# A change to a kernel

A Trainium2 kernel in raw Bass. Each change is traced through the code before it is run; then its result is given, and at the end why.

## The inputs

From the reference program:

~~~python
kernel_name = 'mk_conv_seq_d2_conv_nchw512_r4_27cdda'
~~~

The reference program's inputs, by name, type and shape:

~~~text
x: float32 [4, 128, 16, 16]
L0_conv_w_qkv: float32 [384, 128, 1, 1]
L0_conv_w_dw: float32 [384, 1, 5, 5]
L0_conv_w_pw: float32 [384, 8, 1, 1]
L0_conv_w_proj: float32 [128, 256, 1, 1]
L1_conv_W_theta: float32 [64, 128]
L1_conv_b_theta: float32 [64]
L1_conv_W_phi: float32 [64, 128]
L1_conv_b_phi: float32 [64]
L1_conv_W_fuse: float32 [128, 128]
L1_conv_b_fuse: float32 [128]
~~~

## The kernel

This version passes the check below.

~~~python
from contextlib import ExitStack
import numpy as np
import concourse.bass as bass
from concourse import mybir
F32 = mybir.dt.float32
ALU = mybir.AluOpType
ACT = mybir.ActivationFunctionType
AX_X = mybir.AxisListType.X
P = 128
B, C, H, W = 4, 128, 16, 16
N = H * W
E = 8
HEADS = 16
KINDS = 3
GROUPS = HEADS * KINDS
TAPS = 5
HP, WP = H // 2, W // 2
PR, PCOL = HP + 2, WP + 2
ROW = B * PCOL
PLANE = PR * ROW
WIN = 3
SLOT = HP * ROW
KROWS = WIN * 4 * E
NPIX = B * HP * WP
D = 64
EPS = 1e-15
WARM = 4
Q, K, V = 0, 1, 2
ORDER = (K, Q, V)
CHUNKS = {K: (0, 1, 2, 4), Q: (0, 2, 4), V: (0, 2, 4)}
TLEN = GROUPS * TAPS * TAPS
TPAD = TAPS + 1
TSPAN = TPAD + TLEN
TROW = TSPAN + TAPS * TAPS
TFILL = -(-2 * E * TROW // P)
def shape_constants():
    p = np.arange(P)[:, None]
    m = np.arange(P)[None, :]
    same0 = p % HEADS == m % HEADS
    same1 = p // E == m // E
    cross = p // E == m % HEADS
    gather = p == m % 32 // E * 32 + m // 32 * E + m % E
    pick0 = (p % 32 < HEADS) & (p % HEADS == m % HEADS)
    pick1 = (p % 2 == 0) & (p % 32 // 2 == m // E)
    u, py, px = p // 32, p // 16 % 2, p // 8 % 2
    valid = []
    for v in range(WIN):
        for aa, bb in ((0, 0), (0, 1), (1, 0), (1, 1)):
            dy = 2 * u + py - (1 - aa)
            dx = 2 * v + px - (1 - bb)
            valid.append((dy >= 0) & (dy < TAPS) & (dx >= 0) & (dx < TAPS))
    total = (p % E == m[:, :32] % E) & (p // 32 == m[:, :32] // E)
    parts = [same0, same1, pick0, pick1, cross, gather, total, *valid]
    return np.concatenate([np.asarray(a, np.float32) for a in parts], axis=1)
def conv_attention_kernel(nc, x, w_qkv, w_dw, w_pw, w_proj, w_theta, b_theta, w_phi, b_phi,
                          w_fuse, b_fuse, const_in, out):
    with ExitStack() as ctx:
        def sb(name, *shape):
            return ctx.enter_context(nc.sbuf_tensor(name, list(shape), F32))
        def sem(name):
            return ctx.enter_context(nc.semaphore(name))
        xs = sb("xs", P, B, N)
        wqkv_n = sb("wqkv_n", P, KINDS, C)
        wpw_n = sb("wpw_n", P, KINDS, E)
        wproj_n = sb("wproj_n", P, 2 * P)
        wfuse_n = sb("wfuse_n", P, C)
        wth_n = sb("wth_n", D, C)
        wph_n = sb("wph_n", D, C)
        bth = sb("bth", D, 1)
        bph = sb("bph", D, 1)
        bfu = sb("bfu", P, 1)
        bth_s = sb("bth_s", D, 1)
        ident = sb("ident", P, P)
        consts = sb("consts", P, 6 * P + 32 + 4 * WIN)
        same = [consts[:, 0:P], consts[:, P:2 * P]]
        pick = consts[:, 2 * P:4 * P].rearrange("p (a m) -> p a m", a=2)
        pick_b = sb("pick_b", P, B, 2, P)
        cross, gather = consts[:, 4 * P:5 * P], consts[:, 5 * P:6 * P]
        total = consts[:, 6 * P:6 * P + 32]
        valid = consts[0:KROWS, 6 * P + 32:6 * P + 32 + 4 * WIN]
        warm = sb("warm", P, N)
        wqkv_t = sb("wqkv_t", P, KINDS, P)
        wpw_r = sb("wpw_r", P, KINDS, WIN * 4, E)
        wpw_t = sb("wpw_t", KROWS, GROUPS * E)
        wproj_t = sb("wproj_t", P, 2, P)
        wfuse_t = sb("wfuse_t", P, C)
        wth_t = sb("wth_t", P, D)
        wph_t = sb("wph_t", P, D)
        taps = sb("taps", KROWS, TSPAN)
        wsel = sb("wsel", KROWS, GROUPS, 4 * WIN)
        wconv = sb("wconv", KROWS, KINDS, HEADS, 4 * WIN, E)
        planes = sb("planes", P, KINDS, 4, PLANE)
        slots = sb("slots", KROWS, KINDS, HEADS, SLOT)
        rq = [sb(f"rq{a}", P, B, N) for a in range(2)]
        kt0 = sb("kt0", P, B, 2, P)
        vt0 = sb("vt0", P, B, 2, P)
        conv = sb("conv", P, KINDS, 4, NPIX)
        kt1 = sb("kt1", P, 2, 4, P)
        vt1 = sb("vt1", P, 2, 4, P)
        vk = [sb(f"vk{a}", P, B, P) for a in range(2)]
        ks = [sb(f"ks{a}", P, B, 32) for a in range(2)]
        m2 = [sb(f"m2{a}", P, B, P) for a in range(2)]
        ksum0 = sb("ksum0", P, B)
        ksum1 = sb("ksum1", P, 4, B)
        k_copy = sb("k_copy", P, N)
        den = [sb(f"den{a}", P, N) for a in range(2)]
        rden = [sb(f"rden{a}", P, N) for a in range(2)]
        qs = [sb(f"qs{a}", P, B, N) for a in range(2)]
        x1 = sb("x1", P, B, N)
        theta = sb("theta", D, B, N)
        phi = sb("phi", D, B, N)
        gf = sb("gf", P, B, 2, C)
        nmx = sb("nmx", P, B, 2)
        rs = sb("rs", P, B, 2)
        rrs = sb("rrs", P, B, 2)
        kn, vn = qs[1], x1
        spare = planes[:, :, :, :].rearrange("p k a l -> p (k a l)")
        pr = spare[:, 0:2 * B * N].rearrange("p (b q n) -> p b q n", b=B, q=2)
        pt = spare[:, 2 * B * N:4 * B * N].rearrange("p (b k n) -> p b k n", b=B, k=2)
        pn = conv[:, :, :, :].rearrange("p k r n -> p (k r n)")[:, 0:2 * B * N].rearrange(
            "p (b q n) -> p b q n", b=B, q=2)
        ys = kt0[:, :, :, :].rearrange("p b t c -> p b (t c)")
        bank = [ctx.enter_context(nc.psum_tensor(f"bank{i}", [P, 512], F32)) for i in range(8)]
        taps_d = nc.dram_tensor("taps_d", [P * TFILL], F32, kind="Internal").ap()
        planes_d = [nc.dram_tensor(f"planes_d{k}", [4, P, PLANE], F32, kind="Internal").ap()
                    for k in range(KINDS)]
        ld_wqkv, ld_x, ld_const = sem("ld_wqkv"), sem("ld_x"), sem("ld_const")
        ld_wpw, ld_wproj, ld_wl1, ld_bias = sem("ld_wpw"), sem("ld_wproj"), sem("ld_wl1"), sem("ld_bias")
        taps_cleared, taps_in_dram, ld_taps = sem("taps_cleared"), sem("taps_in_dram"), sem("ld_taps")
        planes_in_dram = [sem(f"planes_in_dram{k}") for k in range(KINDS)]
        ld_slots = {(k, r): sem(f"ld_slots{k}{r}") for k in ORDER for r in CHUNKS[k][:-1]}
        stored = sem("stored")
        border_zero, warm_set, ident_set = sem("border_zero"), sem("warm_set"), sem("ident_set")
        pick_zero, pick_set = sem("pick_zero"), sem("pick_set")
        wconv_pool, wconv_dve, wsel_done = sem("wconv_pool"), sem("wconv_dve"), sem("wsel_done")
        wt_mm, wt_out = sem("wt_mm"), sem("wt_out")
        wpw_copied = sem("wpw_copied")
        wpw_mm, wpw_out = sem("wpw_mm"), sem("wpw_out")
        wpr_mm, wpr_out = sem("wpr_mm"), sem("wpr_out")
        wl1_mm, wl1_out = sem("wl1_mm"), sem("wl1_out")
        nat_mm, nat_act, nat_dve = sem("nat_mm"), sem("nat_act"), sem("nat_dve")
        rq0_act, rq0_dve = sem("rq0_act"), sem("rq0_dve")
        kn_act, kn_dve, vn_act, vn_dve = sem("kn_act"), sem("kn_dve"), sem("vn_act"), sem("vn_dve")
        kt0_mm, vt0_mm, kt0_out = sem("kt0_mm"), sem("vt0_mm"), sem("kt0_out")
        vt0_dve, vt0_act = sem("vt0_dve"), sem("vt0_act")
        vk_mm = [sem(f"vk_mm{a}") for a in range(2)]
        vk_out = [sem(f"vk_out{a}") for a in range(2)]
        den_mm = [sem(f"den_mm{a}") for a in range(2)]
        den_out = [sem(f"den_out{a}") for a in range(2)]
        rden_out = [sem(f"rden_out{a}") for a in range(2)]
        m2_mm = [sem(f"m2_mm{a}") for a in range(2)]
        m2_out = [sem(f"m2_out{a}") for a in range(2)]
        m2_last_out = sem("m2_last_out")
        bc_mm = [sem(f"bc_mm{a}") for a in range(2)]
        qs_out = [sem(f"qs_out{a}") for a in range(2)]
        conv_mm, conv_act, conv_dve = sem("conv_mm"), sem("conv_act"), sem("conv_dve")
        tr_k_mm, tr_v_mm, kt1_out = sem("tr_k_mm"), sem("tr_v_mm"), sem("kt1_out")
        vt1_act, vt1_dve = sem("vt1_act"), sem("vt1_dve")
        natq_mm, rq1_act, rq1_dve = sem("natq_mm"), sem("rq1_act"), sem("rq1_dve")
        proj_mm, x1_out, tot_mm = sem("proj_mm"), sem("x1_out"), sem("tot_mm")
        ks0_sum, ks1_sum, ks_out = sem("ks0_sum"), sem("ks1_sum"), [sem(f"ks_out{a}") for a in range(2)]
        tf_mm, tp_out, gf_out = sem("tf_mm"), sem("tp_out"), sem("gf_out")
        bias_scaled, f_mm, nmx_out, exp_out = sem("bias_scaled"), sem("f_mm"), sem("nmx_out"), sem("exp_out")
        rrs_out, pn_out = sem("rrs_out"), sem("pn_out")
        pt_mm, pt_out = sem("pt_mm"), [sem(f"pt_out{b}") for b in range(B)]
        y_mm, y_out = sem("y_mm"), sem("y_out")
        def parity(t, py, px, order="y b x"):
            v = t[:, :, :].rearrange(f"c b (y p x q) -> c p q {order}", p=2, q=2, y=HP, x=WP)
            return v[:, py, px]
        def split(i, order="y b x"):
            return bank[i][:, :].rearrange(f"c (q {order}) -> c q {order}", q=2, b=B, y=HP, x=WP)
        def conv_weights(kind, heads):
            sel = wsel[:, :, :].rearrange("p (h k) w -> p k h w", k=KINDS)[:, kind, heads]
            pw = wpw_t[:, :].rearrange("p (h k o) -> p k h o", k=KINDS, o=E)[:, kind, heads]
            shape = [KROWS, heads.stop - heads.start, 4 * WIN, E]
            return (wconv[:, kind, heads], sel.unsqueeze(3).broadcast_to(shape),
                    pw.unsqueeze(2).broadcast_to(shape))
        def plane_rows(kind, py):
            v = planes[:, kind, 2 * py:2 * py + 2, ROW:PLANE - ROW]
            return v.rearrange("c q (m x) -> c q m x", x=PCOL)[:, :, :, 1:1 + WP]
        def plane_bank(kind, py):
            return bank[NAT[kind][py]][:, :].rearrange("c (q m x) -> c q m x", q=2, x=WP)
        NAT = {K: (4, 5), Q: (0, 3), V: (6, 7)}
        CONV = {K: (0, 3), Q: (1, 2), V: (0, 3)}
        DEN, SUMS, TR = 5, (6, 7), {K: (5, 6), V: (4, 7)}
        SPREAD, VK, M2 = ((4, 7), (1, 2)), ((4, 4), (1, 2)), ((6, 7), (4, 7))
        NATQ = (4, 7)
        FIRST, SECOND = (0, 3, 5, 6), (1, 2, 4, 7)
        def conv_out(kind, half):
            return conv[:, kind, 2 * half:2 * half + 2, :].rearrange("p r n -> p (r n)")
        def tokens(t, pair):
            return t[:, 2 * pair:2 * pair + 2].rearrange("p b t c -> p (b t c)")
        def by_phase(t, pair):
            return t[:, pair].rearrange("p a (h e) -> p h a e", e=E)
        def unbordered(t, py):
            return t[:, :, :].rearrange("c b (p m x) -> c p m b x", p=2, x=WP)[:, py]
        def nat_bank(kind, py):
            return bank[NAT[kind][py]][:, :].rearrange("c (m b x) -> c m b x", b=B, x=WP)
        def v_by_token(pair):
            return (tokens(vt0, pair).rearrange("p (t h e) -> p t e h", e=E, h=HEADS),
                    bank[6 + pair][:, :].rearrange("p (t e h) -> p t e h", e=E, h=HEADS))
        def m2_half(a, pair):
            return (m2[a][:, 2 * pair:2 * pair + 2, :].rearrange("p b c -> p (b c)"), bank[M2[a][pair]][:, 0:2 * P])
        def tr_bank(i):
            return bank[i][:, :].rearrange("p (h a e) -> p h a e", a=4, e=E)
        block = ctx.enter_context(nc.Block())
        @block.sync
        def _(sp):
            sp.dma_start(wqkv_n[:, :, :], w_qkv.rearrange("(n p) c u v -> p n (c u v)", p=P)).then_inc(ld_wqkv, 16)
            sp.wait_ge(warm_set, 1)
            sp.dma_start(taps_d.rearrange("(p t) -> p t", p=P), warm[:, 0:TFILL]).then_inc(taps_cleared, 16)
            sp.dma_start(wpw_n[:, :, :], w_pw.rearrange("(n p) c u v -> p n (c u v)", p=P)).then_inc(ld_wpw, 16)
            sp.wait_ge(taps_cleared, 16)
            for px in range(2):
                rows = taps_d[px * E * TROW:(px + 1) * E * TROW].rearrange("(c t) -> c t", c=E)
                sp.dma_start(rows[:, TPAD - px:TPAD - px + TLEN].rearrange("c (g t) -> g c t", t=TAPS * TAPS),
                             w_dw.rearrange("(g c) o u v -> g c (o u v)", c=E)).then_inc(taps_in_dram, 16)
            sp.dma_start(wproj_n[:, :], w_proj.rearrange("o c u v -> o (c u v)")).then_inc(ld_wproj, 16)
            sp.dma_start(wfuse_n[:, :], w_fuse).then_inc(ld_wl1, 16)
            sp.dma_start(wth_n[:, :], w_theta).then_inc(ld_wl1, 16)
            sp.dma_start(wph_n[:, :], w_phi).then_inc(ld_wl1, 16)
            sp.dma_start(bth[:, :], b_theta.rearrange("(p o) -> p o", o=1)).then_inc(ld_bias, 16)
            sp.dma_start(bph[:, :], b_phi.rearrange("(p o) -> p o", o=1)).then_inc(ld_bias, 16)
            sp.dma_start(bfu[:, :], b_fuse.rearrange("(p o) -> p o", o=1)).then_inc(ld_bias, 16)
            sp.wait_ge(taps_in_dram, 32)
            src = bass.AP(taps_d.tensor, taps_d.offset, [[TAPS, 2 * WIN], [TROW, 2 * E], [1, TSPAN]])
            sp.dma_start(taps[:, :], src).then_inc(ld_taps, 16)
            def planes_out(i):
                sp.wait_ge(nat_act, i + 1)
                sp.wait_ge(nat_dve, i + 1)
                sp.dma_start(planes_d[ORDER[i]].rearrange("a p l -> p a l"),
                             planes[:, ORDER[i], :, :]).then_inc(planes_in_dram[ORDER[i]], 16)
            def slots_in(kind, n):
                first, end = CHUNKS[kind][n:n + 2]
                heads = slice(4 * first, 4 * end)
                sp.wait_ge(planes_in_dram[kind], 16)
                src = planes_d[kind].rearrange("a (c g) l -> (a c) g l", c=E)
                for u in range(WIN):
                    sp.dma_start(slots[32 * u:32 * (u + 1), kind, heads, :],
                                 src[:, heads, u * ROW:u * ROW + SLOT]).then_inc(ld_slots[kind, first], 16)
            sp.wait_ge(border_zero, 2)
            planes_out(0)
            planes_out(1)
            slots_in(K, 0)
            slots_in(K, 1)
            slots_in(K, 2)
            slots_in(Q, 0)
            planes_out(2)
            slots_in(Q, 1)
            slots_in(V, 0)
            slots_in(V, 1)
            for b in range(B):
                sp.wait_ge(y_out, b + 1)
                sp.dma_start(out[b].rearrange("c h w -> c (h w)"), ys[:, b, :]).then_inc(stored, 16)
            sp.wait_ge(stored, 16 * B)
        @block.gpsimd
        def _(pool):
            nc.gpsimd.memset(ident[:, :], 0.0).then_inc(ident_set, 1)
            pool.wait_ge(ident_set, 1)
            nc.gpsimd.affine_select(out=ident[:, :], in_=ident[:, :], compare_op=ALU.not_equal, fill=1.0,
                                    base=0, pattern=[[-1, P]], channel_multiplier=1).then_inc(ident_set, 1)
            pool.dma_start(consts[:, :], const_in).then_inc(ld_const, 16)
            allp = planes[:, :, :, :].rearrange("c k a l -> c (k a) l")
            rows = allp.rearrange("c a (r l) -> c a r l", r=PR)
            nc.gpsimd.memset(rows[:, :, 0:PR:PR - 1, :], 0.0).then_inc(border_zero, 1)
            cols = allp[:, :, ROW:PLANE - ROW].rearrange("c a (m x) -> c a m x", x=PCOL)
            nc.gpsimd.memset(cols[:, :, :, 0:PCOL:PCOL - 1], 0.0).then_inc(border_zero, 1)
            nc.gpsimd.memset(pick_b[:, :, :, :], 0.0).then_inc(pick_zero, 1)
            pool.wait_ge(ld_const, 16)
            pool.wait_ge(pick_zero, 1)
            for b in range(B):
                rows = slice(32 * b, 32 * (b + 1))
                if b:
                    pool.wait_ge(pick_set, b)
                nc.gpsimd.tensor_copy(pick_b[rows, b], pick[rows]).then_inc(pick_set, 1)
            pool.wait_ge(ld_taps, 16)
            for aa in range(2):
                at = TAPS * aa
                src = taps[:, at:at + TLEN].rearrange("p (g t) -> p g t", t=TAPS * TAPS)[:, :, 0:2 * WIN]
                src = src.rearrange("p g (v b) -> p g v b", b=2)
                m = valid.rearrange("p (v a b) -> p a v b", a=2, b=2)[:, aa].unsqueeze(1).broadcast_to([KROWS, GROUPS, WIN, 2])
                dst = wsel[:, :, :].rearrange("p g (v a b) -> p a g v b", a=2, b=2)[:, aa]
                nc.gpsimd.tensor_tensor(dst, src, m, ALU.mult).then_inc(wsel_done, 1)
            pool.wait_ge(pick_set, B)
            pool.wait_ge(wsel_done, 2)
            pool.wait_ge(wpw_out, 1)
            for kind in (Q, V):
                nc.gpsimd.tensor_tensor(*conv_weights(kind, slice(0, HEADS)), ALU.mult).then_inc(wconv_pool, 1)
        @block.scalar
        def _(act):
            act.dma_start(xs[:, :, :], x.rearrange("b c h w -> c b (h w)")).then_inc(ld_x, 16)
            act.wait_ge(ld_wpw, 16)
            nc.scalar.activation(wpw_r[:, :, :, :], wpw_n[:, :, :].unsqueeze(2).broadcast_to([P, KINDS, WIN * 4, E]),
                                 ACT.Copy).then_inc(wpw_copied, 1)
            def plain_key_sums(images):
                act.wait_ge(kn_act, 1)
                act.wait_ge(kn_dve, 1)
                for b in images:
                    if b:
                        act.wait_ge(ks0_sum, b)
                    nc.scalar.activation(k_copy[:, :], kn[:, b, :], ACT.Copy, accum_out=ksum0[:, b:b + 1]).then_inc(ks0_sum, 1)
            for i, kind in enumerate(ORDER):
                act.wait_ge(nat_mm, 2 * i + 1)
                nc.scalar.activation(plane_rows(kind, 0), plane_bank(kind, 0), ACT.Copy).then_inc(nat_act, 1)
                if kind == K:
                    nc.scalar.activation(unbordered(kn, 0), nat_bank(K, 0), ACT.Relu).then_inc(kn_act, 1)
                if kind == Q:
                    for px in range(2):
                        nc.scalar.activation(parity(rq[0], 0, px), split(NAT[Q][0])[:, px], ACT.Relu).then_inc(rq0_act, 1)
                    plain_key_sums((0, 1))
                if kind == V:
                    nc.scalar.activation(unbordered(vn, 0), nat_bank(V, 0), ACT.Copy).then_inc(vn_act, 1)
                    plain_key_sums((2, 3))
            for pair in range(2):
                act.wait_ge(kt0_mm, pair + 1)
                nc.scalar.activation(tokens(kt0, pair), bank[4 + pair][:, :], ACT.Copy).then_inc(kt0_out, 1)
            act.wait_ge(vt0_mm, 2)
            nc.scalar.activation(*v_by_token(1), ACT.Copy).then_inc(vt0_act, 1)
            act.wait_ge(wpr_mm, 1)
            nc.scalar.activation(wproj_t[:, :, :].rearrange("p a c -> p (a c)"), bank[1][:, 0:2 * P], ACT.Copy).then_inc(wpr_out, 1)
            act.wait_ge(wl1_mm, 1)
            nc.scalar.activation(wfuse_t[:, :], bank[2][:, 0:C], ACT.Copy).then_inc(wl1_out, 1)
            nc.scalar.activation(wth_t[:, :], bank[2][:, C:C + D], ACT.Copy).then_inc(wl1_out, 1)
            nc.scalar.activation(wph_t[:, :], bank[2][:, C + D:C + 2 * D], ACT.Copy).then_inc(wl1_out, 1)
            for pair in range(2):
                act.wait_ge(m2_mm[0], pair + 1)
                nc.scalar.activation(*m2_half(0, pair), ACT.Copy).then_inc(m2_out[0], 1)
            for i, kind in enumerate(ORDER):
                act.wait_ge(conv_mm, 2 * i + 1)
                nc.scalar.activation(conv_out(kind, 0), bank[CONV[kind][0]][:, :],
                                     ACT.Relu if kind == K else ACT.Copy).then_inc(conv_act, 1)
                if kind == Q:
                    for pair in range(2):
                        act.wait_ge(tr_k_mm, pair + 1)
                        nc.scalar.activation(by_phase(kt1, pair), tr_bank(TR[K][pair]), ACT.Copy).then_inc(kt1_out, 1)
                    act.wait_ge(natq_mm, 1)
                    for bb in range(2):
                        nc.scalar.activation(parity(rq[1], 1, 1 - bb, "b y x"), split(NATQ[0], "b y x")[:, bb],
                                             ACT.Relu).then_inc(rq1_act, 1)
            act.wait_ge(tr_v_mm, 1)
            nc.scalar.activation(by_phase(vt1, 0), tr_bank(TR[V][0]), ACT.Copy).then_inc(vt1_act, 1)
            act.wait_ge(m2_mm[1], 1)
            nc.scalar.activation(*m2_half(1, 0), ACT.Copy).then_inc(m2_out[1], 1)
            act.wait_ge(ld_bias, 48)
            act.wait_ge(bias_scaled, 1)
            def theta_phi(b):
                act.wait_ge(tf_mm, b + 1)
                src = bank[SECOND[b]]
                nc.scalar.activation(theta[:, b, :], src[0:D, 0:N], ACT.Identity, bias=bth_s[:, 0:1],
                                     scale=D ** -0.5).then_inc(tp_out, 1)
                nc.scalar.activation(phi[:, b, :], src[D:2 * D, 0:N], ACT.Identity, bias=bph[:, 0:1]).then_inc(tp_out, 1)
            def values(b):
                nc.scalar.activation(gf[:, b].rearrange("p k c -> p (k c)"), bank[SECOND[b]][:, N:2 * N],
                                     ACT.Copy).then_inc(gf_out, 1)
            def exponentials(b):
                act.wait_ge(nmx_out, b + 1)
                for qc in range(2):
                    nc.scalar.activation(pr[:, b, qc, :], bank[FIRST[b]][:, qc * N:(qc + 1) * N], ACT.Exp,
                                         bias=nmx[:, b, qc:qc + 1],
                                         accum_out=rs[:, b, qc:qc + 1]).then_inc(exp_out, 1)
            def transposed(b):
                act.wait_ge(pt_mm, b + 1)
                nc.scalar.activation(pt[:, b].rearrange("p k n -> p (k n)"), bank[SECOND[b]][:, :], ACT.Copy).then_inc(pt_out[b], 1)
            for step, b in ((theta_phi, 0), (values, 0), (theta_phi, 1), (values, 1), (theta_phi, 2), (exponentials, 0),
                            (values, 2), (theta_phi, 3), (exponentials, 1), (values, 3), (exponentials, 2), (transposed, 1),
                            (exponentials, 3), (transposed, 3)):
                step(b)
        @block.vector
        def _(dve):
            nc.vector.memset(warm[:, :], 0.0).then_inc(warm_set, 1)
            dve.wait_ge(wt_mm, 1)
            src = bank[1][:, 0:KINDS * P].rearrange("c (h k e) -> c k e h", k=KINDS, e=E)
            for kind in ORDER:
                nc.vector.tensor_copy(wqkv_t[:, kind].rearrange("c (e h) -> c e h", e=E), src[:, kind]).then_inc(wt_out, 1)
            for i, kind in enumerate(ORDER):
                dve.wait_ge(nat_mm, 2 * i + 2)
                nc.vector.tensor_copy(plane_rows(kind, 1), plane_bank(kind, 1)).then_inc(nat_dve, 1)
                if kind == K:
                    nc.vector.tensor_scalar_max(unbordered(kn, 1), nat_bank(K, 1), 0.0).then_inc(kn_dve, 1)
                if kind == Q:
                    for px in range(2):
                        nc.vector.tensor_scalar_max(parity(rq[0], 1, px), split(NAT[Q][1])[:, px], 0.0).then_inc(rq0_dve, 1)
                    dve.wait_ge(wpw_mm, 1)
                    nc.vector.tensor_copy(wpw_t[:, :], bank[2][0:KROWS, 0:GROUPS * E]).then_inc(wpw_out, 1)
                if kind == V:
                    nc.vector.tensor_copy(unbordered(vn, 1), nat_bank(V, 1)).then_inc(vn_dve, 1)
            dve.wait_ge(wsel_done, 2)
            dve.wait_ge(wpw_out, 1)
            nc.vector.tensor_tensor(*conv_weights(K, slice(0, 8)), ALU.mult).then_inc(wconv_dve, 1)
            def attend_sums(a, n):
                dve.wait_ge(vk_mm[a], n + 1)
                if a == 0:
                    shape = [P, B * E, HEADS // 4, 4]
                    for b in range(B):
                        src = bank[VK[0][0]][:, 32 * b:32 * (b + 1)].rearrange("p (e m) -> p e m", m=4)
                        shape = [P, E, HEADS // 4, 4]
                        nc.vector.tensor_tensor(vk[0][:, b, :].rearrange("p (e j m) -> p e j m", j=HEADS // 4, m=4),
                                                src.unsqueeze(2).broadcast_to(shape),
                                                cross.rearrange("p (e j m) -> p e j m", j=HEADS // 4, m=4),
                                                ALU.mult).then_inc(vk_out[0], 1)
                else:
                    shape = [P, 2, HEADS // 4, 32]
                    src = bank[VK[1][n]][:, 0:64].rearrange("p (b m) -> p b m", m=32)
                    nc.vector.tensor_tensor(vk[1][:, n::2, :].rearrange("p b (j m) -> p b j m", m=32),
                                            src.unsqueeze(2).broadcast_to(shape),
                                            same[1].rearrange("p (j m) -> p j m", m=32).unsqueeze(1).broadcast_to(shape),
                                            ALU.mult).then_inc(vk_out[1], 1)
            def key_sums(a, sums):
                shape = [P, B, 2, HEADS] if a == 0 else [P, B, HEADS, 2]
                if a == 0:
                    mask = same[0][:, 0:32].rearrange("p (t h) -> p t h", t=2)
                    dst = ks[0][:, :, :].rearrange("p b (t h) -> p b t h", t=2)
                else:
                    mask = same[1].rearrange("p (h e) -> p h e", e=E)[:, :, 0:2]
                    dst = ks[1][:, :, :].rearrange("p b (h t) -> p b h t", t=2)
                nc.vector.tensor_tensor(dst, sums.unsqueeze(2).unsqueeze(3).broadcast_to(shape),
                                        mask.unsqueeze(1).broadcast_to(shape), ALU.mult).then_inc(ks_out[a], 1)
            def reciprocals(a):
                dve.wait_ge(den_mm[a], 1)
                nc.vector.tensor_scalar_add(den[a][:, :], bank[DEN][:, 0:N], EPS).then_inc(den_out[a], 1)
                dve.wait_ge(den_out[a], 1)
                nc.vector.reciprocal(rden[a][:, :], den[a][:, :]).then_inc(rden_out[a], 1)
            def scale_q(a, pair):
                dve.wait_ge(bc_mm[a], pair + 1)
                o = qs[a][:, 2 * pair:2 * pair + 2, :].rearrange("p b n -> p (b n)")
                q = rq[a][:, 2 * pair:2 * pair + 2, :].rearrange("p b n -> p (b n)")
                nc.vector.tensor_tensor(o, bank[SPREAD[a][pair]][:, :], q, ALU.mult).then_inc(qs_out[a], 1)
            def conv_last_rounds(i):
                kind = ORDER[i]
                dve.wait_ge(conv_mm, 2 * i + 2)
                if kind == K:
                    nc.vector.tensor_scalar_max(conv_out(kind, 1), bank[CONV[kind][1]][:, :], 0.0).then_inc(conv_dve, 1)
                else:
                    nc.vector.tensor_copy(conv_out(kind, 1), bank[CONV[kind][1]][:, :]).then_inc(conv_dve, 1)
            dve.wait_ge(ks0_sum, B)
            key_sums(0, ksum0[:, :])
            dve.wait_ge(vt0_mm, 1)
            nc.vector.tensor_copy(*v_by_token(0)).then_inc(vt0_dve, 1)
            reciprocals(0)
            attend_sums(0, 0)
            nc.vector.tensor_tensor(*conv_weights(K, slice(8, HEADS)), ALU.mult).then_inc(wconv_dve, 1)
            conv_last_rounds(0)
            for half in range(2):
                dve.wait_ge((conv_act, conv_dve)[half], 1)
                src = conv[:, K, 2 * half:2 * half + 2, :].rearrange("p r (b n) -> p r b n", b=B)
                nc.vector.tensor_reduce(ksum1[:, 2 * half:2 * half + 2, :], src, AX_X, ALU.add).then_inc(ks1_sum, 1)
            scale_q(0, 0)
            scale_q(0, 1)
            conv_last_rounds(1)
            dve.wait_ge(tot_mm, 1)
            key_sums(1, bank[6][:, 0:B])
            dve.wait_ge(natq_mm, 2)
            for bb in range(2):
                nc.vector.tensor_scalar_max(parity(rq[1], 0, 1 - bb, "b y x"), split(NATQ[1], "b y x")[:, bb],
                                            0.0).then_inc(rq1_dve, 1)
            reciprocals(1)
            conv_last_rounds(2)
            scale_q(1, 0)
            scale_q(1, 1)
            dve.wait_ge(tr_v_mm, 2)
            nc.vector.tensor_copy(by_phase(vt1, 1), tr_bank(TR[V][1])).then_inc(vt1_dve, 1)
            attend_sums(1, 0)
            attend_sums(1, 1)
            dve.wait_ge(m2_mm[1], 2)
            nc.vector.tensor_copy(*m2_half(1, 1)).then_inc(m2_last_out, 1)
            def first_layer(b):
                dve.wait_ge(proj_mm, b + 1)
                nc.vector.tensor_tensor(x1[:, b, :], bank[FIRST[b]][:, 0:N], xs[:, b, :], ALU.add).then_inc(x1_out, 1)
            def maxima(b):
                dve.wait_ge(f_mm, b + 1)
                nc.vector.tensor_reduce(nmx[:, b, :], bank[FIRST[b]][:, :].rearrange("p (q n) -> p q n", q=2),
                                        AX_X, ALU.max, negate=True).then_inc(nmx_out, 1)
            def normalize(b):
                dve.wait_ge(exp_out, 2 * b + 2)
                nc.vector.reciprocal(rrs[:, b, :], rs[:, b, :]).then_inc(rrs_out, 1)
                dve.wait_ge(rrs_out, b + 1)
                for qc in range(2):
                    nc.vector.tensor_scalar_mul(pn[:, b, qc, :], pr[:, b, qc, :], rrs[:, b, qc:qc + 1]).then_inc(pn_out, 1)
            def transposed(b):
                dve.wait_ge(pt_mm, b + 1)
                nc.vector.tensor_copy(pt[:, b].rearrange("p k n -> p (k n)"), bank[SECOND[b]][:, :]).then_inc(pt_out[b], 1)
            def result(b):
                dve.wait_ge(y_mm, b + 1)
                nc.vector.scalar_tensor_tensor(ys[:, b, :], bank[FIRST[b]][:, 0:N], bfu[:, 0:1], x1[:, b, :],
                                               ALU.add, ALU.add).then_inc(y_out, 1)
            dve.wait_ge(ld_bias, 48)
            nc.vector.tensor_scalar_mul(bth_s[:, :], bth[:, :], D ** -0.5).then_inc(bias_scaled, 1)
            for step, b in ((first_layer, 0), (first_layer, 1), (first_layer, 2), (first_layer, 3), (maxima, 0),
                            (maxima, 1), (normalize, 0), (maxima, 2), (transposed, 0), (normalize, 1), (maxima, 3),
                            (normalize, 2), (result, 0), (transposed, 2), (normalize, 3),
                            (result, 1), (result, 2), (result, 3)):
                step(b)
        @block.tensor
        def _(pe):
            pe.wait_ge(warm_set, 1)
            for _ in range(WARM):
                nc.tensor.matmul(bank[3][:, 0:N], warm[:, 0:P], warm[:, :], start=True, stop=True)
            pe.wait_ge(ld_wqkv, 16)
            pe.wait_ge(ident_set, 2)
            for n in range(KINDS):
                last = nc.tensor.transpose(bank[1][:, n * P:(n + 1) * P], wqkv_n[:, n, :], ident[:, :])
            last.then_inc(wt_mm, 1)
            pe.wait_ge(ld_x, 16)
            def natural(i):
                kind = ORDER[i]
                pe.wait_ge(wt_out, i + 1)
                for py in range(2):
                    for px in range(2):
                        last = nc.tensor.matmul(bank[NAT[kind][py]][:, px * NPIX:(px + 1) * NPIX],
                                                wqkv_t[:, kind, :], parity(xs, py, px), start=True, stop=True)
                    last.then_inc(nat_mm, 1)
            natural(0)
            natural(1)
            pe.wait_ge(wpw_copied, 1)
            for n in range(KINDS):
                src = wpw_r[:, n].rearrange("p s e -> p (s e)")
                last = nc.tensor.transpose(bank[2][0:KROWS, n * P:(n + 1) * P], src, ident[:, :])
            last.then_inc(wpw_mm, 1)
            natural(2)
            pe.wait_ge(ld_wproj, 16)
            nc.tensor.transpose(bank[1][:, 0:P], wproj_n[:, 0:P], ident[:, :])
            nc.tensor.transpose(bank[1][:, P:2 * P], wproj_n[:, P:2 * P], ident[:, :]).then_inc(wpr_mm, 1)
            def plain_tokens(t, banks, done):
                for pair in range(2):
                    for n in range(4):
                        b, py = 2 * pair + n // 2, n % 2
                        last = nc.tensor.transpose(bank[banks[pair]][:, n * P:(n + 1) * P],
                                                   t[:, b, py * P:(py + 1) * P], ident[:, :])
                    last.then_inc(done, 1)
            pe.wait_ge(kn_act, 1)
            pe.wait_ge(kn_dve, 1)
            plain_tokens(kn, (4, 5), kt0_mm)
            pe.wait_ge(ld_wl1, 48)
            pe.wait_ge(wpw_out, 1)
            nc.tensor.transpose(bank[2][:, 0:C], wfuse_n[:, :], ident[:, :])
            nc.tensor.transpose(bank[2][:, C:C + D], wth_n[:, :], ident[0:D, 0:D])
            nc.tensor.transpose(bank[2][:, C + D:C + 2 * D], wph_n[:, :], ident[0:D, 0:D]).then_inc(wl1_mm, 1)
            pe.wait_ge(vn_act, 1)
            pe.wait_ge(vn_dve, 1)
            plain_tokens(vn, (6, 7), vt0_mm)
            def denominators(a):
                pe.wait_ge(ks_out[a], 1)
                pe.wait_ge((rq0_act, rq1_act)[a], 2)
                pe.wait_ge((rq0_dve, rq1_dve)[a], 2)
                for b in range(B):
                    last = nc.tensor.matmul(bank[DEN][32 * b:32 * (b + 1), 0:N], ks[a][:, b, :], rq[a][:, b, :],
                                            start=True, stop=True)
                last.then_inc(den_mm[a], 1)
            def projected_sums(a):
                pe.wait_ge(vk_out[a], (B, 2)[a])
                for pair in range(2):
                    for s in range(2):
                        last = nc.tensor.matmul(bank[M2[a][pair]][:, s * P:(s + 1) * P], vk[a][:, 2 * pair + s, :],
                                                wproj_t[:, a, :], start=True, stop=True)
                    last.then_inc(m2_mm[a], 1)
            def spread(a, pair):
                pe.wait_ge(rden_out[a], 1)
                pe.wait_ge(pick_set, B)
                for s in range(2):
                    b = 2 * pair + s
                    last = nc.tensor.matmul(bank[SPREAD[a][pair]][:, s * N:(s + 1) * N], pick_b[:, b, a, :], rden[a][:, :],
                                            start=True, stop=True)
                last.then_inc(bc_mm[a], 1)
            def convolve(i, r):
                kind = ORDER[i]
                if (kind, r) in ld_slots:
                    pe.wait_ge(ld_slots[kind, r], 16 * WIN)
                dst = bank[CONV[kind][r // 2]]
                at = r % 2 * NPIX
                for v in range(WIN):
                    for j in range(4):
                        h = 4 * r + j
                        w = wconv[:, kind, h, 4 * v:4 * (v + 1), :].rearrange("p a o -> p (a o)")
                        src = slots[:, kind, h, :].rearrange("p (y b x) -> p b y x", b=B, x=PCOL)[:, :, :, v:v + WP]
                        last = nc.tensor.matmul(dst[32 * j:32 * (j + 1), at:at + NPIX], w, src,
                                                start=v == 0, stop=v == WIN - 1)
                if r % 2:
                    last.then_inc(conv_mm, 1)
            def by_token(kind, pair, done):
                for r in range(4):
                    src = conv[:, kind, r, pair * P:(pair + 1) * P]
                    last = nc.tensor.transpose(bank[TR[kind][pair]][:, r * P:(r + 1) * P], src, ident[:, :])
                last.then_inc(done, 1)
            pe.wait_ge(kt0_out, 2)
            denominators(0)
            pe.wait_ge(vt0_dve, 1)
            pe.wait_ge(vt0_act, 1)
            for b in range(B):
                for t in range(2):
                    for j in range(4):
                        k4 = kt0[:, b, t, :].rearrange("p (e h) -> p e h", e=E)[:, :, 4 * j:4 * j + 4]
                        dst = bank[VK[0][0]][32 * j:32 * (j + 1), 32 * b:32 * (b + 1)]
                        last = nc.tensor.matmul(dst, vt0[:, b, t, 32 * j:32 * (j + 1)], k4, start=t == 0, stop=t == 1)
            last.then_inc(vk_mm[0], 1)
            pe.wait_ge(wconv_dve, 1)
            convolve(0, 0)
            convolve(0, 1)
            pe.wait_ge(wpr_out, 1)
            projected_sums(0)
            pe.wait_ge(wconv_dve, 2)
            convolve(0, 2)
            convolve(0, 3)
            spread(0, 0)
            pe.wait_ge(m2_out[0], 2)
            spread(0, 1)
            pe.wait_ge(wconv_pool, 1)
            convolve(1, 0)
            convolve(1, 1)
            pe.wait_ge(conv_act, 1)
            pe.wait_ge(conv_dve, 1)
            by_token(K, 0, tr_k_mm)
            by_token(K, 1, tr_k_mm)
            pe.wait_ge(wl1_out, 3)
            convolve(1, 2)
            convolve(1, 3)
            pe.wait_ge(wconv_pool, 2)
            convolve(2, 0)
            pe.wait_ge(kt1_out, 2)
            pe.wait_ge(ks1_sum, 2)
            for r in range(4):
                last = nc.tensor.matmul(bank[6][32 * r:32 * (r + 1), 0:B], total, ksum1[:, r, :], start=True, stop=True)
            last.then_inc(tot_mm, 1)
            pe.wait_ge(conv_act, 2)
            pe.wait_ge(conv_dve, 2)
            pe.wait_ge(qs_out[0], 2)
            for aa in range(2):
                for bb in range(2):
                    w = gather[:, 32 * (2 * aa + bb):32 * (2 * aa + bb + 1)]
                    for r in range(4):
                        last = nc.tensor.matmul(bank[NATQ[aa]][32 * r:32 * (r + 1), bb * NPIX:(bb + 1) * NPIX], w,
                                                conv[:, Q, r, :], start=True, stop=True)
                last.then_inc(natq_mm, 1)
            convolve(2, 1)
            denominators(1)
            convolve(2, 2)
            convolve(2, 3)
            spread(1, 0)
            spread(1, 1)
            pe.wait_ge(conv_act, 3)
            pe.wait_ge(conv_dve, 3)
            by_token(V, 0, tr_v_mm)
            by_token(V, 1, tr_v_mm)
            def project(b, a):
                if a == 0:
                    pe.wait_ge(den_out[1], 1)
                    pe.wait_ge(ks_out[1], 1)
                else:
                    pe.wait_ge((m2_out[1], m2_last_out)[b // 2], 1)
                    pe.wait_ge(qs_out[1], b // 2 + 1)
                last = nc.tensor.matmul(bank[FIRST[b]][:, 0:N], m2[a][:, b, :], qs[a][:, b, :],
                                        start=a == 0, stop=a == 1)
                if a == 1:
                    last.then_inc(proj_mm, 1)
            def theta_phi_values(b):
                pe.wait_ge(x1_out, b + 1)
                dst = bank[SECOND[b]]
                nc.tensor.matmul(dst[0:D, 0:N], wth_t[:, :], x1[:, b, :], start=True, stop=True)
                nc.tensor.matmul(dst[D:2 * D, 0:N], wph_t[:, :], x1[:, b, :], start=True, stop=True)
                for kc in range(2):
                    last = nc.tensor.matmul(dst[:, N + kc * C:N + (kc + 1) * C], x1[:, b, kc * P:(kc + 1) * P],
                                            wfuse_t[:, :], start=True, stop=True)
                last.then_inc(tf_mm, 1)
            def scores(b):
                pe.wait_ge(tp_out, 2 * b + 2)
                for qc in range(2):
                    last = nc.tensor.matmul(bank[FIRST[b]][:, qc * N:(qc + 1) * N], theta[:, b, qc * P:(qc + 1) * P],
                                            phi[:, b, :], start=True, stop=True)
                last.then_inc(f_mm, 1)
            def transpose_probs(b):
                pe.wait_ge(pn_out, 2 * b + 2)
                pe.wait_ge(gf_out, b + 1)
                for kc in range(2):
                    for qc in range(2):
                        at = kc * N + qc * P
                        last = nc.tensor.transpose(bank[SECOND[b]][:, at:at + P], pn[:, b, qc, kc * P:(kc + 1) * P], ident[:, :])
                last.then_inc(pt_mm, 1)
            def attend(b):
                pe.wait_ge(pt_out[b], 1)
                for kc in range(2):
                    last = nc.tensor.matmul(bank[FIRST[b]][:, 0:N], gf[:, b, kc, :], pt[:, b, kc, :],
                                            start=kc == 0, stop=kc == 1)
                last.then_inc(y_mm, 1)
            project(0, 0)
            project(1, 0)
            pe.wait_ge(vt1_act, 1)
            pe.wait_ge(vt1_dve, 1)
            for s in range(2):
                pe.wait_ge(qs_out[1], s + 1)
                rows = slice(D * s, D * (s + 1))
                for pair in range(2):
                    for ph in range(4):
                        for j in range(4):
                            cols = slice(32 * j, 32 * (j + 1))
                            last = nc.tensor.matmul(bank[VK[1][s]][cols, 32 * pair:32 * (pair + 1)], vt1[rows, pair, ph, cols],
                                                    kt1[rows, pair, ph, cols], start=ph == 0, stop=ph == 3)
                last.then_inc(vk_mm[1], 1)
            project(2, 0)
            project(3, 0)
            projected_sums(1)
            for b in range(B):
                project(b, 1)
            for step, b in ((theta_phi_values, 0), (theta_phi_values, 1), (theta_phi_values, 2), (scores, 0),
                            (theta_phi_values, 3), (scores, 1), (scores, 2), (transpose_probs, 0), (scores, 3),
                            (transpose_probs, 1), (attend, 0), (transpose_probs, 2), (attend, 1),
                            (transpose_probs, 3), (attend, 2), (attend, 3)):
                step(b)
_INS = ["x", "L0_conv_w_qkv", "L0_conv_w_dw", "L0_conv_w_pw", "L0_conv_w_proj", "L1_conv_W_theta",
        "L1_conv_b_theta", "L1_conv_W_phi", "L1_conv_b_phi", "L1_conv_W_fuse", "L1_conv_b_fuse"]
def kernel(**inputs):
    import concourse.bacc as bacc
    from concourse.bass_utils import run_bass_kernel_spmd
    nc = bacc.Bacc("TRN2", target_bir_lowering=False, num_devices=1)
    arrays = {n: np.ascontiguousarray(inputs[n]) for n in _INS}
    arrays["shape_constants"] = shape_constants()
    args, in_map = [], {}
    for name, a in arrays.items():
        in_map[f"in_{name}"] = a
        args.append(nc.dram_tensor(f"in_{name}", a.shape, mybir.dt.from_np(a.dtype), kind="ExternalInput").ap())
    out = nc.dram_tensor("out_0", (B, C, H, W), F32, kind="ExternalOutput").ap()
    conv_attention_kernel(nc, *args, out)
    r = run_bass_kernel_spmd(nc, [in_map], core_ids=[0])
    return r.results[0]["out_0"]
~~~

## The check

Each version is built for the chip and then run in the instruction-level simulator with its race detector on. The run must end, and the outputs must be finite and agree with the reference within bounds. A version can fail by a data race, a semaphore race, a deadlock, NaN or inf, wrong values, a read of memory that it has not written, or a refusal by the build. The simulator fills memory that was never written with NaN and refuses most reads of bytes that still belong to an earlier tile. The race detector takes semaphore waits and drains, with what follows from them, as order. Queue order serves between TensorE's matmuls and transposes, except in the row-tile case below; on another engine it does not order a compute instruction's write after an earlier compute instruction's read, whatever the distance. It also counts as data races, when nothing orders them, two engines on one PSUM bank and 32-partition quadrant, reads included; two matmuls from different row tiles of one tiling mode into one bank and quadrant; and two Pool instructions in which different Q7 cores both read or both write the same 16 partitions, the cores being counted from each operand's start partition. A wait on an engine's compute instruction covers its earlier compute instructions. Most reads of SBUF or PSUM bytes last written under another tensor's name are refused, padding included.

## Change 1, to the kernel above

~~~diff
--- before.py
+++ after.py
@@ -24,7 +24,7 @@
 NPIX = B * HP * WP
 D = 64
 EPS = 1e-15
-WARM = 4
+WARM = 2
 Q, K, V = 0, 1, 2
 ORDER = (K, Q, V)
 CHUNKS = {K: (0, 1, 2, 4), Q: (0, 2, 4), V: (0, 2, 4)}
@@ -215,13 +215,6 @@
                 rows = taps_d[px * E * TROW:(px + 1) * E * TROW].rearrange("(c t) -> c t", c=E)
                 sp.dma_start(rows[:, TPAD - px:TPAD - px + TLEN].rearrange("c (g t) -> g c t", t=TAPS * TAPS),
                              w_dw.rearrange("(g c) o u v -> g c (o u v)", c=E)).then_inc(taps_in_dram, 16)
-            sp.dma_start(wproj_n[:, :], w_proj.rearrange("o c u v -> o (c u v)")).then_inc(ld_wproj, 16)
-            sp.dma_start(wfuse_n[:, :], w_fuse).then_inc(ld_wl1, 16)
-            sp.dma_start(wth_n[:, :], w_theta).then_inc(ld_wl1, 16)
-            sp.dma_start(wph_n[:, :], w_phi).then_inc(ld_wl1, 16)
-            sp.dma_start(bth[:, :], b_theta.rearrange("(p o) -> p o", o=1)).then_inc(ld_bias, 16)
-            sp.dma_start(bph[:, :], b_phi.rearrange("(p o) -> p o", o=1)).then_inc(ld_bias, 16)
-            sp.dma_start(bfu[:, :], b_fuse.rearrange("(p o) -> p o", o=1)).then_inc(ld_bias, 16)
             sp.wait_ge(taps_in_dram, 32)
             src = bass.AP(taps_d.tensor, taps_d.offset, [[TAPS, 2 * WIN], [TROW, 2 * E], [1, TSPAN]])
             sp.dma_start(taps[:, :], src).then_inc(ld_taps, 16)
@@ -259,20 +252,17 @@
             pool.wait_ge(ident_set, 1)
             nc.gpsimd.affine_select(out=ident[:, :], in_=ident[:, :], compare_op=ALU.not_equal, fill=1.0,
                                     base=0, pattern=[[-1, P]], channel_multiplier=1).then_inc(ident_set, 1)
-            pool.dma_start(consts[:, :], const_in).then_inc(ld_const, 16)
             allp = planes[:, :, :, :].rearrange("c k a l -> c (k a) l")
             rows = allp.rearrange("c a (r l) -> c a r l", r=PR)
             nc.gpsimd.memset(rows[:, :, 0:PR:PR - 1, :], 0.0).then_inc(border_zero, 1)
             cols = allp[:, :, ROW:PLANE - ROW].rearrange("c a (m x) -> c a m x", x=PCOL)
             nc.gpsimd.memset(cols[:, :, :, 0:PCOL:PCOL - 1], 0.0).then_inc(border_zero, 1)
+            pool.dma_start(consts[:, :], const_in).then_inc(ld_const, 16)
             nc.gpsimd.memset(pick_b[:, :, :, :], 0.0).then_inc(pick_zero, 1)
+            pool.dma_start(bth[:, :], b_theta.rearrange("(p o) -> p o", o=1)).then_inc(ld_bias, 16)
+            pool.dma_start(bph[:, :], b_phi.rearrange("(p o) -> p o", o=1)).then_inc(ld_bias, 16)
+            pool.dma_start(bfu[:, :], b_fuse.rearrange("(p o) -> p o", o=1)).then_inc(ld_bias, 16)
             pool.wait_ge(ld_const, 16)
-            pool.wait_ge(pick_zero, 1)
-            for b in range(B):
-                rows = slice(32 * b, 32 * (b + 1))
-                if b:
-                    pool.wait_ge(pick_set, b)
-                nc.gpsimd.tensor_copy(pick_b[rows, b], pick[rows]).then_inc(pick_set, 1)
             pool.wait_ge(ld_taps, 16)
             for aa in range(2):
                 at = TAPS * aa
@@ -282,6 +272,12 @@
                 dst = wsel[:, :, :].rearrange("p g (v a b) -> p a g v b", a=2, b=2)[:, aa]
                 nc.gpsimd.tensor_tensor(dst, src, m, ALU.mult).then_inc(wsel_done, 1)
             pool.wait_ge(pick_set, B)
+            pool.wait_ge(pick_zero, 1)
+            for b in range(B):
+                rows = slice(32 * b, 32 * (b + 1))
+                if b:
+                    pool.wait_ge(pick_set, b)
+                nc.gpsimd.tensor_copy(pick_b[rows, b], pick[rows]).then_inc(pick_set, 1)
             pool.wait_ge(wsel_done, 2)
             pool.wait_ge(wpw_out, 1)
             for kind in (Q, V):
@@ -289,6 +285,10 @@
         @block.scalar
         def _(act):
             act.dma_start(xs[:, :, :], x.rearrange("b c h w -> c b (h w)")).then_inc(ld_x, 16)
+            act.dma_start(wproj_n[:, :], w_proj.rearrange("o c u v -> o (c u v)")).then_inc(ld_wproj, 16)
+            act.dma_start(wfuse_n[:, :], w_fuse).then_inc(ld_wl1, 16)
+            act.dma_start(wth_n[:, :], w_theta).then_inc(ld_wl1, 16)
+            act.dma_start(wph_n[:, :], w_phi).then_inc(ld_wl1, 16)
             act.wait_ge(ld_wpw, 16)
             nc.scalar.activation(wpw_r[:, :, :, :], wpw_n[:, :, :].unsqueeze(2).broadcast_to([P, KINDS, WIN * 4, E]),
                                  ACT.Copy).then_inc(wpw_copied, 1)
@@ -384,6 +384,18 @@
                     nc.vector.tensor_copy(wpw_t[:, :], bank[2][0:KROWS, 0:GROUPS * E]).then_inc(wpw_out, 1)
                 if kind == V:
                     nc.vector.tensor_copy(unbordered(vn, 1), nat_bank(V, 1)).then_inc(vn_dve, 1)
+            def key_sums(a, sums):
+                shape = [P, B, 2, HEADS] if a == 0 else [P, B, HEADS, 2]
+                if a == 0:
+                    mask = same[0][:, 0:32].rearrange("p (t h) -> p t h", t=2)
+                    dst = ks[0][:, :, :].rearrange("p b (t h) -> p b t h", t=2)
+                else:
+                    mask = same[1].rearrange("p (h e) -> p h e", e=E)[:, :, 0:2]
+                    dst = ks[1][:, :, :].rearrange("p b (h t) -> p b h t", t=2)
+                nc.vector.tensor_tensor(dst, sums.unsqueeze(2).unsqueeze(3).broadcast_to(shape),
+                                        mask.unsqueeze(1).broadcast_to(shape), ALU.mult).then_inc(ks_out[a], 1)
+            dve.wait_ge(ks0_sum, B)
+            key_sums(0, ksum0[:, :])
             dve.wait_ge(wsel_done, 2)
             dve.wait_ge(wpw_out, 1)
             nc.vector.tensor_tensor(*conv_weights(K, slice(0, 8)), ALU.mult).then_inc(wconv_dve, 1)
@@ -405,16 +417,6 @@
                                             src.unsqueeze(2).broadcast_to(shape),
                                             same[1].rearrange("p (j m) -> p j m", m=32).unsqueeze(1).broadcast_to(shape),
                                             ALU.mult).then_inc(vk_out[1], 1)
-            def key_sums(a, sums):
-                shape = [P, B, 2, HEADS] if a == 0 else [P, B, HEADS, 2]
-                if a == 0:
-                    mask = same[0][:, 0:32].rearrange("p (t h) -> p t h", t=2)
-                    dst = ks[0][:, :, :].rearrange("p b (t h) -> p b t h", t=2)
-                else:
-                    mask = same[1].rearrange("p (h e) -> p h e", e=E)[:, :, 0:2]
-                    dst = ks[1][:, :, :].rearrange("p b (h t) -> p b h t", t=2)
-                nc.vector.tensor_tensor(dst, sums.unsqueeze(2).unsqueeze(3).broadcast_to(shape),
-                                        mask.unsqueeze(1).broadcast_to(shape), ALU.mult).then_inc(ks_out[a], 1)
             def reciprocals(a):
                 dve.wait_ge(den_mm[a], 1)
                 nc.vector.tensor_scalar_add(den[a][:, :], bank[DEN][:, 0:N], EPS).then_inc(den_out[a], 1)
@@ -432,8 +434,6 @@
                     nc.vector.tensor_scalar_max(conv_out(kind, 1), bank[CONV[kind][1]][:, :], 0.0).then_inc(conv_dve, 1)
                 else:
                     nc.vector.tensor_copy(conv_out(kind, 1), bank[CONV[kind][1]][:, :]).then_inc(conv_dve, 1)
-            dve.wait_ge(ks0_sum, B)
-            key_sums(0, ksum0[:, :])
             dve.wait_ge(vt0_mm, 1)
             nc.vector.tensor_copy(*v_by_token(0)).then_inc(vt0_dve, 1)
             reciprocals(0)
~~~

### Trace

1. The hunks in order.
 - `WARM = 4` becomes 2: fewer matmuls into `bank[3]`.
 - SP loses seven loads: `wproj_n`, `wfuse_n`, `wth_n`, `wph_n`, `bth`, `bph`, `bfu`.
 - Pool: the `consts` DMA moves behind the two border memsets; the three bias loads now go out from Pool on `ld_bias`; the `pick_zero` wait and the four copies into `pick_b` leave their place after `pool.wait_ge(ld_const, 16)`.
 - Pool: the same wait and loop reappear after `pool.wait_ge(pick_set, B)` and before `pool.wait_ge(wsel_done, 2)`.
 - ACT gains the loads of `wproj_n`, `wfuse_n`, `wth_n`, `wph_n`, after the load of `xs`.
 - DVE: `key_sums` is defined earlier, and `dve.wait_ge(ks0_sum, B)` with `key_sums(0, ksum0[:, :])` now precedes `dve.wait_ge(wsel_done, 2)`. The old call before `vt0_mm` is gone.

2. `WARM`. The matmuls write `bank[3][:, 0:N]` with `start=True, stop=True`, from `warm`, after `warm_set`. Nothing reads that result, and `natural(1)` later rewrites bank 3 on the same queue from the same full row tile. Do two trips instead of four leave any byte unwritten? Q's plane with `py=1` is bank 3, and it covers both halves `px*NPIX` with `start=True`. The count has no effect on values.

3. ACT loads. `ld_wproj` gets 16 and PE waits 16; `ld_wl1` gets 3 × 16 = 48 and PE waits 48, the full sum of all three. None of the four buffers has an earlier writer or reader. ACT is an HWDGE issuer, the dtypes agree, and no transpose is asked for. These loads also do not depend on anything, so ACT reaches `act.wait_ge(ld_wpw, 16)` as before. Their move is sound.

4. Bias loads on Pool. `ld_bias` gets 48 from three DMAs; ACT and DVE wait for 48. They are issued before any Pool wait on `ld_const`, so the increments do arrive. `bth`, `bph` and `bfu` have no other writer. This also holds.

5. The border memsets and `consts`. Both memsets keep `border_zero` at 2, which SP waits for. `consts` is written by a DMA counted on `ld_const`. The only wait on that semaphore in the whole kernel is `pool.wait_ge(ld_const, 16)`. Any other engine that reads `consts` can inherit the order from a Pool instruction that stands after that wait.

6. The moved Pool loop. Read as the queue would: `wait ld_const 16`, `wait ld_taps 16`, two `tensor_tensor` with `wsel_done` 1 and 2, then `pool.wait_ge(pick_set, B)`, that is `pick_set >= 4`. Who raises `pick_set`? The sole line is `nc.gpsimd.tensor_copy(pick_b[rows, b], pick[rows]).then_inc(pick_set, 1)`, inside the loop. The loop now stands behind this wait. At the wait, `pick_set` is 0. The first copy (b=0) would bring 1, the last (b=3) 4, and none can be issued, since Pool's own program stops in front of them. PE also waits `pick_set` 4 in `spread`, which raises nothing. Pool stays there on every schedule; `wconv_pool` stays 0 and PE blocks at `spread(0, 0)`.

7. What still runs beside the stuck Pool? `wsel_done` reaches 2, provided `ld_taps` arrives. SP: `taps_cleared` 16, two w_dw copies to `taps_in_dram` 32, then `taps`. No link to `pick_set`. So DVE is not held by the stuck wait until PE stalls at `spread`.

8. DVE's `key_sums(0, ...)`. Its operands are `ksum0`, written by ACT, and `mask = same[0][:, 0:32]`, where `same[0]` is `consts[:, 0:P]`. Output is `ks[0]`, 4 × 32 columns. `ksum0` is covered by `dve.wait_ge(ks0_sum, B)`: four activations, counts 1, 2, 3, 4. What covers `consts`? Before the change, the call stood behind `dve.wait_ge(wsel_done, 2)`, and `wsel_done` is raised by Pool after its `ld_const` wait, which carried the order. Now that wait comes after the call.

9. Can another chain carry it? The waits on DVE before the call are `wt_mm`, `nat_mm` up to 6, `wpw_mm` and `ks0_sum` 4.
 - PE behind `nat_mm` and `wpw_mm` has waited on `warm_set`, `ld_wqkv`, `ident_set` 2, `ld_x`, `wt_out` and `wpw_copied`. `ident_set` is raised by the memset and `affine_select`, both ahead of the `consts` DMA in Pool's program.
 - ACT behind `ks0_sum` has waited on `ld_wpw`, `nat_mm`, `kn_act`, `kn_dve` and `ks0_sum`.
 None of these reaches `ld_const`. The DMA's write of `consts` and DVE's read of `consts[:, 0:32]` stay unordered. The load will usually have landed by then, which gives right values in practice, but the race detector does not take that as order.

10. Is the call reached although Pool is stuck? `ks0_sum` reaches 2 after Q's planes and 4 after V's. PE gets to `natural(2)` with `wt_out` 3 and `wpw_copied` 1, both free of Pool's later part; `wpw_mm` and banks 6 and 7 are free as well. So DVE performs the read, well before PE's stall at `spread(0, 0)`, which follows `convolve(0, 3)`.

11. The remaining DVE move. `key_sums(0)` writes `ks[0]` once, and PE's `denominators(0)` waits `ks_out[0]` 1. `key_sums(1)` comes much later, behind `wsel_done`, so its read of `same[1]` is ordered. `shape` and `mask` inside the function match the old text.

12. Weighing. Two faults stand, and both hold on every schedule: the unordered read of `consts` by `key_sums(0, ...)`, and Pool's wait for four increments that only its own later copies give. The read occurs while the machine is still moving; the hang shows only when every engine has stopped. Whether the detector reports at the access or only after a completed run cannot be read from the code, and in the latter case the deadlock would be the reported failure. The forecast is a data race on `consts`, with the deadlock close behind.

Verdict before the run: it fails with a data race (chance of passing: 1 in 100).

### Result

The version failed with a data race.

~~~text
RaceCondition: Single-core race (core 0)
READ(consts) without proper synchronization with prior op WRITE(consts) that updates ld_const to 16, but this READ only waited on ld_const >= 0. The prior op is SDMA packets on SWDGE queue 0 (qPoolDynamic) engines 0,1,2,3,4,5,6,7,8,9,10,11,12,13,14,15 (#0 on engine 0).
Prior Instruction I-117 :  PL DMACopy out=[dt.float32@consts_set:[[812, 128], [1, 812]]] in=[dt.float32@in_shape_constants_set:[[812, 128], [1, 812]]] queue=qPoolDynamic mode=Copy oob_is_err=True cce_op=AluOpType.bypass single_packet=False ant_dge_precooked=False  update:S[ld_const]+=16
Current Instruction I-256 : DVE TensorTensor wait:S[ks0_sum]>=4 out=[dt.float32@ks0_set:[[128, 128], [1, 128]]] in=[dt.float32@ksum0_set:[[4, 128], [1, 4], [0, 2], [0, 16]], dt.float32@consts_set:[[812, 128], [0, 4], [1, 32]]] op=AluOpType.mult  update:S[ks_out0]++1
~~~

## Trying a fix

Steps 8 and 9 found it: I-256 on DVE waits ks0_sum>=4 but ld_const >= 0 against I-117's write of consts. DVE needs its own ld_const 16. Step 6's deadlock needs `pool.wait_ge(pick_set, B)` behind the four copies; swapping it with the wsel_done wait supplies that.

~~~diff
--- before.py
+++ after.py
@@ -272,5 +272,5 @@
                 dst = wsel[:, :, :].rearrange("p g (v a b) -> p a g v b", a=2, b=2)[:, aa]
                 nc.gpsimd.tensor_tensor(dst, src, m, ALU.mult).then_inc(wsel_done, 1)
-            pool.wait_ge(pick_set, B)
+            pool.wait_ge(wsel_done, 2)
             pool.wait_ge(pick_zero, 1)
             for b in range(B):
@@ -279,5 +279,5 @@
                     pool.wait_ge(pick_set, b)
                 nc.gpsimd.tensor_copy(pick_b[rows, b], pick[rows]).then_inc(pick_set, 1)
-            pool.wait_ge(wsel_done, 2)
+            pool.wait_ge(pick_set, B)
             pool.wait_ge(wpw_out, 1)
             for kind in (Q, V):
@@ -396,4 +396,5 @@
                                         mask.unsqueeze(1).broadcast_to(shape), ALU.mult).then_inc(ks_out[a], 1)
             dve.wait_ge(ks0_sum, B)
+            dve.wait_ge(ld_const, 16)
             key_sums(0, ksum0[:, :])
             dve.wait_ge(wsel_done, 2)
~~~

The one DMA on `ld_const` gives 16, so DVE's read of `consts` gains a direct order. Pool's copies now precede the wait for their four increments. They start at partitions 0, 32, 64 and 96, where Q7 cores differ from those of the `wsel` products; `wsel_done` at 2 separates them. No new wait depends on work behind it: `ld_taps` and `ld_const` need nothing from DVE's `key_sums`. A hidden race in the moved loads remains a small risk. Chance of passing: 93 in 100.

The patched version passed the check.

The pass confirms the two repairs together; neither repair was tested alone, and the patched version was not run on a chip. The patch cures both faults and keeps the moves. The forecast's "Q7 cores differ" is false for the copy at partition 0, which uses the same cores, and the copy at 96 lies outside the 96 rows of the products. `wsel_done` 2 before the loop is more order than the copies need: `pick_set` 1 already covers the products for the later copies.

## Why change 1 failed

The deciding rule, which the Trainium skill's page "DMA: Bandwidth & Descriptors" gives, is that a DMA's data has landed only at the full semaphore count. Before the change, `dve.wait_ge(wsel_done, 2)` stood ahead of `key_sums(0, ksum0[:, :])` and brought that count to DVE through Pool.

For the second fault the rule is that a queue stops at a wait that only its own later instructions can satisfy. Before the change the four copies stood ahead of `pool.wait_ge(pick_set, B)`.

On a chip the read could take bytes that the DMA has not yet written, and by the code the failing version would hang at Pool's wait there too; neither was run.

The trace in hindsight. The forecast of a data race was right. Steps 8 to 10 decided it, and they hold: the operand `consts`, the missing chain from `ld_const`, and the read being reached while Pool is stuck. PE cannot reach `spread(0, 0)` before that read, because `denominators(0)` needs `ks_out[0]`. The result settles step 12's doubt about which fault is reported: the race came first. The deadlock of step 6 follows from the code but no message reported it.

To carry over. When a call is moved ahead of a semaphore wait, list every operand it reads, constants included, and find for each what still orders the read after its writer's completion, which for a DMA is the full count. When a loop is moved past a wait, check that the wait does not need the increments that the loop gives.
